# A change to a kernel

A Trainium2 kernel in raw Bass. Each change is traced through the code before it is run; then its result is given, and at the end why.

## The inputs

From the reference program:

~~~python
kernel_name = 'mk_hybrid_d2_jaxref_r8_5c1448'
~~~

The reference program's inputs, by name, type and shape:

~~~text
L0_attn_a_hidden_states: float32 [8, 256, 256]
L0_attn_a_q_a_w: float32 [192, 256]
L0_attn_a_q_a_ln_w: float32 [192]
L0_attn_a_q_b_w: float32 [3072, 192]
L0_attn_a_kv_a_w: float32 [128, 256]
L0_attn_a_kv_a_ln_w: float32 [64]
L0_attn_a_kv_b_w: float32 [4096, 64]
L0_attn_a_o_w: float32 [256, 2048]
L0_attn_b_Wq: float32 [256, 2048]
L0_attn_b_Wk: float32 [256, 2048]
L0_attn_b_Wv: float32 [256, 2048]
L0_attn_b_Wa: float32 [256, 16]
L0_attn_b_ba: float32 [16]
L0_attn_b_Wb: float32 [256, 16]
L0_attn_b_bb: float32 [16]
L0_attn_b_Wg: float32 [256, 2048]
L0_attn_b_Wo: float32 [2048, 256]
L0_attn_b_conv_q_w: float32 [2048, 1, 4]
L0_attn_b_conv_q_b: float32 [2048]
L0_attn_b_conv_k_w: float32 [2048, 1, 4]
L0_attn_b_conv_k_b: float32 [2048]
L0_attn_b_conv_v_w: float32 [2048, 1, 4]
L0_attn_b_conv_v_b: float32 [2048]
L0_attn_b_ln_w: float32 [128]
L0_attn_b_ln_b: float32 [128]
L0_ffn_weight: float32 [256, 256]
L0_ffn_bias: float32 [256]
L1_attn_a_Wq_a: float32 [256, 192]
L1_attn_a_q_norm_w: float32 [192]
L1_attn_a_Wq_b: float32 [192, 3072]
L1_attn_a_Wk_rope: float32 [256, 64]
L1_attn_a_Wkv_a: float32 [256, 64]
L1_attn_a_kv_norm_w: float32 [64]
L1_attn_a_Wkv_b: float32 [64, 4096]
L1_attn_a_Wo: float32 [2048, 256]
L1_attn_b_Wq: float32 [256, 256]
L1_attn_b_bq: float32 [256]
L1_attn_b_Wk: float32 [256, 256]
L1_attn_b_bk: float32 [256]
L1_attn_b_Wv: float32 [256, 256]
L1_attn_b_bv: float32 [256]
L1_attn_b_Wo: float32 [256, 256]
L1_attn_b_bo: float32 [256]
L1_ffn_ln1_w: float32 [256]
L1_ffn_ln2_w: float32 [256]
L1_ffn_Wq: float32 [256, 256]
L1_ffn_Wk: float32 [256, 256]
L1_ffn_Wv: float32 [256, 256]
L1_ffn_Wo: float32 [256, 256]
L1_ffn_A: float32 [256, 16]
L1_ffn_B: float32 [16, 1024]
L1_ffn_W_in_base: float32 [1024, 256]
L1_ffn_W_up_base: float32 [1024, 256]
L1_ffn_W_down: float32 [256, 1024]
~~~

## The kernel

This version passes the check below. Parts that the changes do not touch are left out, as marked.

~~~python
import concourse.bass as bass
from concourse import mybir
from collections import namedtuple
from contextlib import ExitStack
F32 = mybir.dt.float32
BF16 = mybir.dt.bfloat16
ALU = mybir.AluOpType
ACT = mybir.ActivationFunctionType
AX = mybir.AxisListType
P = 128
NB = 8
T = 256
NT = T // P
D = 256
KC = D // P
H = 16
MASKED = -1.0e30
HIGHEST = 3.0e38
class Signal:
    def __init__(self, ctx, nc, name, per):
        self.sem = ctx.enter_context(nc.semaphore(name))
        self.per, self.base = per, 0
    def prime(self, eng, iterations):
        eng.sem_inc(self.sem, iterations * self.per)
    def __call__(self, it, k):
        return self.sem, it * self.per + (self.base + 2 * self.per + k)
    def ran(self, iterations):
        self.base += iterations * self.per
class Core:
    def __init__(self, ctx, nc, ins):
        def sb(name, shape, dt=F32):
            return ctx.enter_context(nc.sbuf_tensor(name, shape, dt))
        self.nc, self.ins, self.ctx = nc, ins, ctx
        self.x = sb("x", [P, NB, NT, D])
        self.ident = sb("ident", [P, P])
# ... lines 36 to 46 left out
        self.banks = ctx.enter_context(nc.psum_tensor("bank", [P, 8, 512], F32))
        self.bank = [self.banks[:, i] for i in range(8)]
# ... lines 49 to 57 left out
        sig = lambda name, per: Signal(ctx, nc, name, per)
        self.ln_stats = sig("ln_stats", NT)
        self.ln_mv = sig("ln_mv", NT)
        self.ln_var = sig("ln_var", 1)
        self.ln_rstd = sig("ln_rstd", 1)
        self.ln_out = sig("ln_out", NT)
        self.xnT_in_psum = sig("xnT_in_psum", 1)
        self.xnT_ready = sig("xnT_ready", 1)
        self.x_updated = sig("x_updated", 1)
# ... lines 67 to 71 left out
class Overlay:
    def __init__(self, nc):
        self.nc = nc
        self.base = self.next = -(-nc.sbuf_base // 32) * 32
# ... lines 76 to 84 left out
        self.core, self.ctx, self.name, self.prefix = core, ctx, name, prefix
# ... lines 86 to 98 left out
def load_inputs_sp(core, sp):
    sp.dma_start(core.x[:, 0], core.ins["x"][0]).then_inc(core.first_tokens_in, 16)
    sp.dma_start(core.ident[:], core.ins["ident"][:]).then_inc(core.ident_in, 16)
# ... lines 102 to 128 left out
def ln_normalize_dve(core, dve, it, b):
# ... lines 130 to 132 left out
    for t in range(NT):
        nc.vector.tensor_scalar(core.xn[:, t], core.x[:, b, t], core.mean_var[:, t, 0:1],
                                core.rstd[:, t:t + 1], ALU.subtract,
                                ALU.mult).then_inc(core.ln_out.sem, 1)
# ... lines 137 to 145 left out
def transpose_tokens_pe(core, bank, src, ready, it):
    out = bank[:, :].rearrange("p (c t) -> p c t", c=KC)
    for t in range(NT):
        for c in range(KC):
            last = core.nc.tensor.transpose(out[:, c, t * P:(t + 1) * P], src[:, t, c * P:(c + 1) * P],
                                            core.ident[:])
    return last
QL = 192
QL1 = QL - P
CL = 64
R = 64
LAT = QL + CL + 2 * R
PAIRS = H // 2
class Mla:
    def __init__(self, ctx, core):
        nc = core.nc
        sig = lambda name, per: Signal(ctx, nc, name, per)
        self.lat_in_psum = sig("lat_in_psum", NT)
        self.lat_ready = sig("lat_ready", NT)
        self.squares_ready = sig("squares_ready", 2 * NT)
        self.ms_ready = sig("ms_ready", 1)
        self.ms_eps_ready = sig("ms_eps_ready", 1)
        self.rms_pow = sig("rms_pow", 1)
        self.rms_ready = sig("rms_ready", 1)
        self.norm_ready = sig("norm_ready", 2 * NT)
        self.kpe_products = sig("kpe_products", 2)
        self.kpe_ready = sig("kpe_ready", 1)
        self.latT_in_psum = sig("latT_in_psum", 2)
        self.latT_ready = sig("latT_ready", 2)
        self.v_ready = sig("v_ready", 1)
        self.q_in_psum = sig("q_in_psum", PAIRS)
        self.q_cos = sig("q_cos", PAIRS)
        self.q_sin = sig("q_sin", PAIRS)
        self.q_abs_ready = sig("q_abs_ready", PAIRS)
        self.q_rope_ready = sig("q_rope_ready", PAIRS)
        self.scores_in_psum = sig("a_scores_in_psum", H)
        self.max_ready = sig("a_max_ready", H)
        self.probs_ready = sig("a_probs_ready", H)
# ... lines 184 to 190 stand in the diff
        sem = lambda name: ctx.enter_context(nc.semaphore(name))
        self.small_in, self.queries_in, self.outputs_in = (sem("a_small_in"), sem("a_queries_in"),
                                                           sem("a_outputs_in"))
# ... lines 194 to 196 left out
        self.prep = [self.lat_in_psum, self.lat_ready, self.squares_ready, self.ms_ready,
                     self.ms_eps_ready, self.rms_pow, self.rms_ready, self.norm_ready,
                     self.kpe_products, self.kpe_ready, self.latT_in_psum, self.latT_ready,
# ... lines 200 to 209 stand in the diff
        sem = lambda name: ctx.enter_context(nc.semaphore(name))
        self.loaded, self.ones_set = sem("t_loaded"), sem("t_ones_set")
        self.w_in = sem("t_w_in")
# ... lines 213 to 225 left out
def mla_sublayer(core, g, tern, call, following, opening):
# ... lines 227 to 239 left out
    with ExitStack() as ctx:
        def sb(name, shape, dt=F32):
            return ctx.enter_context(nc.sbuf_tensor(f"{tag}{name}", shape, dt))
        w_lat = sb("w_lat", [P, KC, LAT])
        norm_w = sb("norm_w", [P, QL + CL])
# ... lines 245 to 248 left out
        k_nope = sb("k_nope", [P, H, CL])
        w_v = sb("w_v", [P, H, CL])
        w_o = sb("w_o", [P, H, D])
        lat = sb("lat", [P, NT, LAT])
        squares = sb("squares", [P, NT, QL + CL])
# ... lines 254 to 258 left out
        q_tok = sb("q_tok", [P, NT, QL])
        k_tok = sb("k_tok", [P, NT, CL + R])
# ... lines 261 to 270 left out
        wq0 = sb("wq0", [P, H, P])
        wq1 = sb("wq1", [P, H, P])
        w_out = sb("w_out", [P, PAIRS, D])
# ... lines 274 to 285 stand in the diff
        qT1 = sb("qT1", [P, 2, T])
        values = sb("values", [P, 2, NT, CL])
        q = sb("q", [P, 2, 2, T])
        q_pe0 = q[:].rearrange("p a b t -> p (a b t)").rearrange("p (h r) -> p h r", h=H)
        rope = sb("rope", [P, 2, 2, T])
        rope1, rope2 = rope[:, 0], rope[:, 1]
        q_pe1 = rope[0:QL1].rearrange("p a b t -> p (a b t)").rearrange("p (h r) -> p h r", h=H)
# ... lines 293 to 299 stand in the diff
        queries = [(q_nope, f"{tag}q_nope"), (k_nope[:], f"{tag}k_nope"), (q_pe0, f"{tag}q_pe0"),
                   (q_pe1, f"{tag}q_pe1"), (cosT[:], "cosT"), (sinT[:], "sinT")]
        outputs = [(w_v[:], "w_v"), (w_o[:], "w_o")]
        early_in = 16 * (len(early) + len(tables)) * (call + 1)
        queries_in, outputs_in = 16 * len(queries) * (call + 1), 16 * len(outputs) * (call + 1)
        b_prep, b_q, b_s, b_pT, b_o, b_y = (core.bank[0], core.bank[1], core.bank[3:5],
                                            [core.bank[5], core.bank[2]], core.bank[6],
                                            core.bank[7])
        b_qT1 = b_o[0:QL1, T:2 * T]
        PAIRS_ALL = NB * PAIRS
# ... lines 310 to 326 left out
        def ternary_bias_pool(pool, b):
            pool.wait_ge(*core.ln_out(ternary_at(b), NT))
            pool.wait_ge(tern.loaded, 16 if after_attention else 48)
            nc.gpsimd.tensor_tensor(core.x[:, b], core.x[:, b],
                                    t_bias[:].broadcast_to([P, NT, D]), ALU.add)\
# ... lines 332 to 340 left out
        def ternary_transposes_pe(pe, b):
            pe.wait_ge(*core.ln_out(ternary_at(b), NT))
            if after_attention and b == NB - 2:
                pe.wait_ge(*g.q_cos(0, PAIRS_ALL))
                pe.wait_ge(*g.q_sin(0, PAIRS_ALL))
                pe.wait_ge(*g.q_abs_ready(0, PAIRS_ALL))
# ... lines 347 to 352 left out
        def ternary_copy_act(act, b):
# ... lines 354 to 358 left out
            nc.scalar.copy(ternary_xnT(b)[:].rearrange("p c t -> p (c t)"), ternary_bank(b)[:, :])\
# ... lines 360 to 387 left out
        def ternary_weight_dve(dve):
            step = tern.weight_step
            dve.wait_ge(tern.sum_in_psum, 1)
            nc.vector.tensor_scalar(scale[:], b_y[:, 0:1], 1.0 / (D * D), None, ALU.mult)\
# ... lines 392 to 397 left out
            nc.vector.tensor_scalar(z, w[:], inv[:, 1:2], None, ALU.mult).then_inc(step, 1)
            dve.wait_ge(step, 4)
            nc.vector.tensor_scalar(up, z, 0.5, scale[:, 0:1], ALU.is_gt, ALU.mult)
            nc.vector.tensor_scalar(down, z, -0.5, scale[:, 0:1], ALU.is_lt, ALU.mult)\
# ... lines 402 to 408 left out
        def query_weights_pe(pe, half):
            pe.wait_ge(g.queries_in, queries_in)
            for c in range(2):
                rows = (P, QL1)[c]
                for j in range(8):
                    h = half * 8 + j
                    last = nc.tensor.matmul(core.bank[1 + 2 * half + c][0:rows, j * CL:(j + 1) * CL],
                                            q_nope[:, h, c * P:c * P + rows], k_nope[:, h],
                                            start=True, stop=True)
                last.then_inc(g.wq_in_psum, 1)
        def query_weights_dve(dve):
            for half in range(2):
                for c, dst in ((0, wq0), (1, wq1)):
                    rows = (P, QL1)[c]
                    dve.wait_ge(g.wq_in_psum, 4 * call + 2 * half + c + 1)
                    nc.vector.tensor_copy(
                        dst[0:rows, half * 8:half * 8 + 8, 0:CL],
                        core.bank[1 + 2 * half + c][0:rows].rearrange("p (h c) -> p h c", h=8))\
                        .then_inc(g.wq_ready, 1)
        def query_weights_pool(pool):
            pool.wait_ge(g.queries_in, queries_in)
            nc.gpsimd.tensor_copy(wq0[:, :, CL:P], q_pe0).then_inc(g.pe_copied, 1)
            pool.wait_ge(g.pe_copied, 2 * call + 1)
            nc.gpsimd.tensor_copy(wq1[0:QL1, :, CL:P], q_pe1).then_inc(g.pe_copied, 1)
            pool.wait_ge(g.pe_copied, 2 * call + 2)
        OUT_BANKS = (5, 6, 7, 2)
        def output_weights_pe(pe):
            pe.wait_ge(g.outputs_in, outputs_in)
            for n, bank in enumerate(OUT_BANKS):
                if bank == 7 and after_attention:
                    pe.wait_ge(tern.weight_step, 1)
                for j in range(4):
                    h = 4 * n + j
                    lo = CL * (h % 2)
                    last = nc.tensor.matmul(
                        core.bank[bank][lo:lo + CL, (j // 2) * D:(j // 2 + 1) * D], w_v[:, h],
                        w_o[:, h], start=True, stop=True)
                last.then_inc(g.w_out_in_psum, 1)
        def output_weights_act(act):
            if after_attention:
                act.wait_ge(tern.weight_step, WEIGHT_STEPS)
            for n, bank in enumerate(OUT_BANKS):
                act.wait_ge(g.w_out_in_psum, 4 * call + n + 1)
                nc.scalar.copy(w_out[:, 2 * n:2 * n + 2].rearrange("p a b -> p (a b)"),
# ... lines 453 to 457 left out
        def prep_rms_dve(dve, it):
# ... lines 459 to 461 left out
            nc.vector.tensor_tensor(ms[:], sumsq[:], ms_scale[:], ALU.mult)\
# ... lines 463 to 466 left out
        def prep_norm_dve(dve, it, tiles):
            for t in tiles:
# ... lines 469 to 472 left out
                nc.vector.scalar_tensor_tensor(
                    out=q_tok[:, t], in0=lat[:, t, 0:QL], scalar=inv_rms[:, t, 0:1],
                    in1=norm_w[:, 0:QL], op0=ALU.mult, op1=ALU.mult).then_inc(g.norm_ready.sem, 1)
                nc.vector.scalar_tensor_tensor(
                    out=k_tok[:, t, 0:CL], in0=lat[:, t, QL:QL + CL], scalar=inv_rms[:, t, 1:2],
                    in1=norm_w[:, QL:QL + CL], op0=ALU.mult, op1=ALU.mult)\
                    .then_inc(g.norm_ready.sem, 1)
        def prep_latent_pool(pool, it):
# ... lines 481 to 483 left out
            nc.gpsimd.tensor_tensor(k_t1[:], lat[:, :, QL + CL:QL + CL + R], cos_tok[:],
                                    ALU.mult).then_inc(g.kpe_products.sem, 1)
            nc.gpsimd.tensor_tensor(k_t2[:], lat[:, :, QL + CL + R:LAT], sin_tok[:],
                                    ALU.mult).then_inc(g.kpe_products.sem, 1)
            pool.wait_ge(*g.kpe_products(it, 2))
            pool.wait_ge(*g.latT_in_psum(it, 0))
            nc.gpsimd.tensor_tensor(k_tok[:, :, CL:CL + R], k_t1[:], k_t2[:], ALU.add)\
# ... lines 491 to 496 left out
            nc.gpsimd.tensor_tensor(inv_rms[:], inv_rms0[:], q_scale[:], ALU.mult)\
# ... lines 498 to 515 left out
        def prep_early_act(act, it):
# ... lines 517 to 519 left out
            nc.scalar.copy(core.xnT[:].rearrange("p c t -> p (c t)"), b_prep[:, :])\
                .then_inc(core.xnT_ready.sem, 1)
        def prep_lat_act(act, it, tiles):
            for t in tiles:
# ... lines 524 to 527 left out
                nc.scalar.copy(lat[:, t], b_prep[:, 0:LAT]).then_inc(g.lat_ready.sem, 1)
            for t in tiles:
                act.wait_ge(*g.lat_ready(it, t + 1))
                nc.scalar.activation(squares[:, t, 0:QL], lat[:, t, 0:QL], ACT.Square,
                                     accum_out=sumsq[:, t, 0:1]).then_inc(g.squares_ready.sem, 1)
                nc.scalar.activation(squares[:, t, QL:QL + CL], lat[:, t, QL:QL + CL], ACT.Square,
                                     accum_out=sumsq[:, t, 1:2]).then_inc(g.squares_ready.sem, 1)
        def prep_late_pe(pe, it):
# ... lines 536 to 539 left out
            for t in range(NT):
                nc.tensor.transpose(b_prep[:, t * P:(t + 1) * P], q_tok[:, t, 0:P], core.ident[:])
                last = nc.tensor.transpose(b_prep[:, T + t * P:T + (t + 1) * P], k_tok[:, t],
                                           core.ident[:])
            last.then_inc(g.latT_in_psum.sem, 1)
            for t in range(NT):
                last = nc.tensor.transpose(b_qT1[:, t * P:(t + 1) * P], q_tok[:, t, P:QL],
                                           core.ident[:])
            last.then_inc(g.latT_in_psum.sem, 1)
        def prep_late_act(act, it):
# ... lines 550 to 552 left out
            nc.scalar.copy(latT[:, half].rearrange("p a t -> p (a t)"), b_prep[:, :])\
                .then_inc(g.latT_ready.sem, 1)
            act.wait_ge(*g.latT_in_psum(it, 2))
            nc.scalar.copy(qT1[0:QL1, half], b_qT1).then_inc(g.latT_ready.sem, 1)
        def prep_late_dve(dve, it):
            dve.wait_ge(*g.norm_ready(it, 2 * NT))
            dve.wait_ge(*g.pv_in_psum(it, 0))
            nc.vector.tensor_copy(values[:, (it + 1) % 2], k_tok[:, :, 0:CL])\
                .then_inc(g.v_ready.sem, 1)
        def project_pe(pe, n):
            it, p = n // PAIRS, n % PAIRS
# ... lines 564 to 574 left out
        def rope_dve(dve, n):
            dve.wait_ge(*g.q_in_psum(0, n + 1))
            dve.wait_ge(*g.q_rope_ready(0, n))
            nc.vector.tensor_tensor(
                rope1[CL:P], b_q[CL:P, :].rearrange("p (j t) -> p j t", j=2),
                cosT[CL:P].rearrange("p (j t) -> p j t", j=1).broadcast_to([R, 2, T]),
                ALU.mult).then_inc(g.q_cos.sem, 1)
            for lo in (CL, CL + R // 2):
                rows, other = slice(lo, lo + 32), slice(lo ^ 32, (lo ^ 32) + 32)
                last = nc.vector.tensor_tensor(
                    rope2[other], b_q[rows, :].rearrange("p (j t) -> p j t", j=2),
                    sinT[rows].rearrange("p (j t) -> p j t", j=1).broadcast_to([32, 2, T]),
                    ALU.mult)
            last.then_inc(g.q_sin.sem, 1)
        def rope_pool(pool, n):
# ... lines 590 to 592 left out
            nc.gpsimd.tensor_tensor(q[CL:P, n % 2], rope1[CL:P], rope2[CL:P], ALU.add)\
                .then_inc(g.q_rope_ready.sem, 1)
        def abs_act(act, n):
            act.wait_ge(*g.q_in_psum(0, n + 1))
            act.wait_ge(*g.scores_in_psum(0, 2 * n - 2))
            nc.scalar.copy(q[0:CL, n % 2].rearrange("p j t -> p (j t)"), b_q[0:CL, :])\
                .then_inc(g.q_abs_ready.sem, 1)
        def scores_pe(pe, n, j):
            h, keys = 2 * n + j, latT[:, (n // PAIRS) % 2, 1]
# ... lines 602 to 610 left out
        def max_dve(dve, n, j):
            h = 2 * n + j
            dve.wait_ge(*g.scores_in_psum(0, h + 1))
            dve.wait_ge(*g.probsT_in_psum(0, h + 1 - AHEAD))
            for t, cols in enumerate((slice(0, P), slice(P, 3 * P))):
                last = masked_max_dve(core, probs[:, h % AHEAD, cols], b_s[j][:, cols], cols,
                                      nmax[:, h % AHEAD, t:t + 1])
            last.then_inc(g.max_ready.sem, 1)
        def exp_act(act, n, j):
            h = 2 * n + j
            act.wait_ge(*g.max_ready(0, h + 1))
            if j == 0:
                act.wait_ge(*g.recip_ready(0, n - 1))
            for t, cols in enumerate((slice(0, P), slice(P, 3 * P))):
                own = probs[:, h % AHEAD, cols]
                last = nc.scalar.activation(own, own, ACT.Exp, scale=-1.0,
                                            bias=nmax[:, h % AHEAD, t:t + 1],
                                            accum_out=sums[:, n % 2, j, t:t + 1])
            last.then_inc(g.probs_ready.sem, 1)
        def transposes_pe(pe, n, j):
            h = 2 * n + j
# ... lines 632 to 665 stand in the diff
                pe.wait_ge(*g.v_ready(it - 1, 1))
            pe.wait_ge(*g.probsT_ready(0, 2 * n + 2))
            pe.wait_ge(*g.oT_ready(0, n))
            for j in range(2):
                nc.tensor.matmul(b_o[CL * j:CL * (j + 1), 0:T], values[:, it % 2, 0],
                                 probsT[:, j, 0:T], start=True, stop=False,
                                 tile_position=(0, CL * j), skip_group_check=True)
            for j in range(2):
                last = nc.tensor.matmul(b_o[CL * j:CL * (j + 1), P:T], values[:, it % 2, 1],
                                        probsT[:, j, T:3 * P], start=False, stop=True,
                                        tile_position=(0, CL * j), skip_group_check=True)
# ... lines 677 to 688 stand in the diff
            if p == 0:
                pe.wait_ge(*core.x_updated(it, 0))
            for t in range(NT):
                last = nc.tensor.matmul(b_y[:, t * D:(t + 1) * D], oT[:, n % 2, t * P:(t + 1) * P],
                                        w_out[:, p], start=(p == 0 and t == 0),
                                        stop=(p == PAIRS - 1), skip_group_check=True)
            last.then_inc(g.y_done.sem, 1)
        def residual_dve(dve, it):
            dve.wait_ge(*g.y_done(it, PAIRS))
# ... lines 698 to 702 left out
        with nc.Block() as block:
            @block.sync
            def _(sp):
# ... lines 706 to 711 left out
                if after_attention:
                    sp.dma_start(core.mask[:], ins["mask"][:]).then_inc(core.mask_in, 16)
                    sp.dma_start(t_bias[:], ins["f0_b"].rearrange("(o n) d -> o n d", o=1)
                                 .broadcast_to([P, 1, D])).then_inc(tern.loaded, 16)
# ... lines 716 to 732 left out
            def _(pe):
# ... lines 734 to 747 left out
                    ternary_transposes_pe(pe, 1)
                    ternary_y_pe(pe, 1)
                query_weights_ready_pe(pe)
# ... lines 751 to 757 stand in the diff
                    if n < PAIRS_ALL:
                        scores_pe(pe, n, 0)
# ... lines 760 to 769 stand in the diff
                        if p in (2, 3):
                            prep_lat_pe(pe, it, [p - 2])
                        if p == 5:
# ... lines 773 to 778 left out
                    if stream_slot >= 0:
                        opening.pe(pe, stream_slot)
                    if last_slot == 1:
# ... lines 782 to 790 stand in the diff
                        opening.project_pe(pe, last_slot - 2)
                if after_attention:
                    pe.wait_ge(tern.added, NB - 1)
                    opening.kk_pe(pe, 0)
                    ternary_transposes_pe(pe, NB - 1)
                    ternary_y_pe(pe, NB - 1)
                    opening.n_pe(pe, 0)
            @block.vector
            def _(dve):
# ... lines 800 to 819 left out
                if not after_attention:
                    ternary_add_dve(dve, 1)
                rope_dve(dve, 0)
# ... lines 823 to 829 stand in the diff
                    if n < PAIRS_ALL:
                        max_dve(dve, n, 0)
                        max_dve(dve, n, 1)
                    if last_slot == 1:
                        ln_normalize_dve(core, dve, DELTA_AT, 0)
                    if it + 1 < NB and p == 1:
# ... lines 836 to 843 stand in the diff
                        if p == 5:
                            prep_norm_dve(dve, it, [1])
                            prep_late_dve(dve, it)
                    if n + 2 < PAIRS_ALL:
                        rope_dve(dve, n + 2)
                    if n < PAIRS_ALL:
# ... lines 850 to 862 left out
                    if last_slot == 0:
                        dve.wait_ge(tern.added, 1)
                        ln_stats_dve(core, dve, DELTA_AT, 0)
                    if last_slot == 2:
                        opening.set_up_dve(dve)
                    if 3 <= last_slot < PAIRS:
                        opening.taps_dve(dve, 0, last_slot - 3)
                    if last_slot == PAIRS:
# ... lines 871 to 877 stand in the diff
                    ln_normalize_dve(core, dve, ternary_at(NB - 1), NB - 1)
                    opening.decay_dve(dve, 0)
                    opening.last_dve(dve, 0)
# ... lines 881 to 883 left out
            def _(act):
                if after_attention:
                    core.xnT_ready.prime(act, 1)
                else:
                    act.dma_start(w_ste[:], tern.w_rows).then_inc(tern.loaded, 16)
                    act.dma_start(t_bias[:], ins["f0_b"].rearrange("(o n) d -> o n d", o=1)
                                  .broadcast_to([P, 1, D])).then_inc(tern.loaded, 16)
# ... lines 891 to 904 left out
                for n in range(PAIRS_ALL + 1):
                    it, p = n // PAIRS, n % PAIRS
                    last_slot = n - (NB - 1) * PAIRS if after_attention else -1
                    stream_slot = n - (NB - 1) * PAIRS if not after_attention else -1
                    if n < PAIRS_ALL:
                        exp_act(act, n, 0)
                        exp_act(act, n, 1)
                    if n + 2 < PAIRS_ALL:
# ... lines 913 to 922 left out
                    if stream_slot >= 0:
                        opening.act(act, stream_slot)
                    if last_slot == 1:
# ... lines 926 to 937 stand in the diff
                        opening.evacuate_act(act, last_slot - 2)
                if after_attention:
# ... lines 940 to 947 left out
            def _(pool):
# ... lines 949 to 969 left out
                for n in range(PAIRS_ALL):
                    it, p = n // PAIRS, n % PAIRS
                    pool.wait_ge(*g.q_rope_ready(0, min(n + 2, PAIRS_ALL)))
# ... lines 973 to 975 left out
                    if n + 2 < PAIRS_ALL:
# ... lines 977 to 980 left out
                    if n == (NB - 1) * PAIRS and after_attention:
                        ln_rstd_pool(core, pool, DELTA_AT)
                    if n == (NB - 1) * PAIRS + 1 and after_attention:
                        opening.set_up_pool(pool)
                    if ternary_in(it) is not None:
                        if p == 5:
# ... lines 987 to 994 stand in the diff
                    opening.silu(pool, 0, 2)
                    opening.silu(pool, 0, 3)
                    ln_rstd_pool(core, pool, ternary_at(NB - 1))
                    opening.silu(pool, 0, 4)
                    ternary_bias_pool(pool, NB - 1)
        if after_attention:
# ... lines 1001 to 1008 stand in the diff
UNITS = NB * CHUNKS
ALL_GROUPS = NB * GROUPS
LEVELS = 6
STEPS = LEVELS + 2
HALF = P // 2
# ... lines 1014 to 1020 left out
        sem = lambda name: ctx.enter_context(core.nc.semaphore(name))
# ... lines 1022 to 1062 left out
def delta_sublayer(core, mla, tern, w):
    nc, ins = core.nc, core.ins
    with ExitStack() as ctx:
# ... lines 1066 to 1085 left out
        b_proj, b_kk, b_y, b_o, b_qk, b_out = (core.bank[0], core.bank[1], core.bank[4],
# ... lines 1087 to 1099 left out
        def set_up_dve(dve):
            dve.wait_ge(core.ident_in, 16)
            nc.vector.tensor_copy(core.ident_bf[:], core.ident[:])
            nc.vector.memset(running[:, 0:1], 1.0)
            for r in range(2):
                rows = slice(r * HALF, (r + 1) * HALF)
                for n, factor in enumerate((-1.0, 1.0, 1.0, 2.0, 2.0)):
                    nc.vector.tensor_scalar(signs[rows, n * HALF:(n + 1) * HALF],
                                            core.ident[rows, rows], factor, None, ALU.mult)
# ... lines 1109 to 1113 left out
        def xnT_act(act, b, rounds):
# ... lines 1115 to 1117 left out
            nc.scalar.copy(core.xnT[:].rearrange("p c t -> p (c t)"), b_proj[:, :])\
# ... lines 1119 to 1136 left out
        def ab_raw_act(act):
            act.wait_ge(g.ab_in_psum, 1)
            nc.scalar.copy(alphaT[:], b_proj[0:H, 0:T])
            nc.scalar.copy(beta[:, 0].rearrange("p t h -> p (t h)"), b_proj[:, T:T + NT * H])\
                .then_inc(g.ab_raw, 1)
        def ab_act(act, b):
# ... lines 1143 to 1151 left out
            own = beta[:, b % 2].rearrange("p t h -> p (t h)")
            nc.scalar.activation(alphaT[:], b_qk[0:H, 0:T] if b > 0 else alphaT[:], ACT.Sigmoid,
                                 bias=b_a[:])
            nc.scalar.activation(own, b_qk[:, T:T + NT * H] if b > 0 else own, ACT.Sigmoid)\
                .then_inc(g.ab_ready, 1)
        def ab_dve(dve, b):
# ... lines 1158 to 1161 left out
            nc.vector.tensor_scalar(wide(nbeta[:, b % 2]), wide(beta[:, b % 2]), -1.0, None,
                                    ALU.mult).then_inc(g.beta_ready, 1)
            nc.vector.tensor_tensor_scan(running[:, 1:P + 1], alphaT[:, P:T], zeros[:], 1.0,
                                         ALU.mult, ALU.add).then_inc(g.running_ready, 1)
# ... lines 1166 to 1170 left out
        def alpha_sp(sp, u):
# ... lines 1172 to 1175 left out
            sp.dma_start(alpha[u % 2][:], rows.rearrange("(o h) t -> o h t", o=1)
                         .broadcast_to([P, GH, P])).then_inc(g.alpha_in[u % 2], 16)
            if c == 0:
                need(sp, g.kq_decayed, 2 * (u // 2))
                rows = running_d[b, grp * GH:(grp + 1) * GH]
                sp.dma_start(g_decay[:], rows.rearrange("(o h) t -> o h t", o=1)
                             .broadcast_to([P, GH, P + 1])).then_inc(g.running_in, 16)
# ... lines 1183 to 1197 left out
        def evacuate_act(act, q):
# ... lines 1199 to 1215 left out
            nc.scalar.copy(wide(raw[:, r % 2]), b_proj[:, :]).then_inc(g.proj_out, 1)
        def taps_dve(dve, G, r):
# ... lines 1218 to 1220 left out
            for d in range(1, TAPS):
                if d > 1:
                    dve.wait_ge(g.tap_done, 3 * (G * CONV + r) + d - 1)
                for j in range(2):
                    h = (G % GROUPS) * GH + 2 * (r % 2) + j
                    last = nc.vector.scalar_tensor_tensor(
                        out=convolved(G, r)[:, j, d:T], in0=raw[:, r % 2, j, 0:T - d],
                        scalar=taps[:, r // 2, h, 3 - d:4 - d], in1=convolved(G, r)[:, j, d:T],
                        op0=ALU.mult, op1=ALU.add)
# ... lines 1230 to 1236 left out
        def silu(eng, G, r):
# ... lines 1238 to 1249 left out
            else:
                nc.gpsimd.tensor_tensor((qT if r < 4 else vT)[G % 2][:, hp:hp + 2], convolved(G, r),
                                        sigm[:, r % 2], ALU.mult).then_inc(g.qkv_ready, 1)
# ... lines 1253 to 1303 left out
        def n_act(act, u):
            act.wait_ge(g.n_in_psum, u + 1)
            need(act, g.step_in_psum, STEPS * (u - 2) + LEVELS + 1)
            nc.scalar.copy(wide(n0[u % 2][:]), b_kk[:, :]).then_inc(g.n_ready, 1)
# ... lines 1308 to 1314 left out
        def k_act(act, u):
# ... lines 1316 to 1318 left out
            nc.scalar.copy(wide(k_tok[:]), b_kk[:, :]).then_inc(g.k_ready, 1)
# ... lines 1320 to 1324 left out
        def sb(name, shape, dt=F32):
            return ctx.enter_context(nc.sbuf_tensor(f"d_{name}", shape, dt))
# ... lines 1327 to 1343 left out
        o_n, oT, og = (sb(n, [P, GH, P]) for n in ("o_n", "oT", "og"))
# ... lines 1345 to 1356 left out
        def v_act(act, u):
# ... lines 1358 to 1360 left out
            nc.scalar.copy(wide(v_tok[:, u % 2]), b_qk[:, :]).then_inc(g.v_ready, 1)
# ... lines 1362 to 1444 left out
        def step_act(act, u, l):
            act.wait_ge(g.step_in_psum, STEPS * u + l + 1)
            if l < LEVELS - 1:
                nc.scalar.copy(power[:], b_step[:, :, 0:3 * P]).then_inc(g.step_out, 1)
# ... lines 1449 to 1456 left out
        def corner_pe(pe, u):
            pe.wait_ge(g.step_out, STEPS * u + LEVELS)
            for j in range(GH):
                pair, c = j // 2, j % 2
                cols = slice(3 * P + pair * HALF, 3 * P + (pair + 1) * HALF)
# ... lines 1462 to 1468 left out
        def corner_act(act, u):
            act.wait_ge(g.step_in_psum, STEPS * u + LEVELS + 1)
            nc.scalar.copy(corner[:], b_step[:, :, 3 * P:4 * P]).then_inc(g.step_out, 1)
        def join_pe(pe, u):
# ... lines 1473 to 1476 left out
            for j in range(GH):
                pair, c = j // 2, j % 2
                cols = half(pair)
# ... lines 1480 to 1503 left out
        def y_act(act, e):
# ... lines 1505 to 1507 left out
            nc.scalar.copy(wide(y[:]), b_y[:, :]).then_inc(g.y_ready, 1)
# ... lines 1509 to 1525 left out
        def state_act(act, e):
# ... lines 1527 to 1530 left out
            nc.scalar.copy(wide(state[:]), b_y[:, :]).then_inc(g.state_ready, 1)
# ... lines 1532 to 1805 left out
HD = D // H
GS = 4
# ... lines 1808 to 1812 left out
VW = 32
# ... lines 1814 to 1827 left out
OT_DEEP = 4
# ... lines 1829 to 1846 left out
class Small:
    def __init__(self, ctx, core):
        sem = lambda name: ctx.enter_context(core.nc.semaphore(name))
# ... lines 1850 to 1857 left out
        self.probs_ready = sem("probs_ready")
        self.probsT_in_psum = sem("probsT_in_psum")
        self.copied_act, self.copied_dve = sem("probsT_copied_act"), sem("probsT_copied_dve")
        self.pv_in_psum, self.turned = sem("spv_in_psum"), sem("s_turned")
        self.recip_ready, self.scaled = sem("s_recip_ready"), sem("s_scaled")
        self.oT_ready = sem("s_oT_ready")
# ... lines 1864 to 1890 left out
def small_stream(core, mla, tern, wf, wr, out):
    nc = core.nc
    with ExitStack() as ctx:
        def sb(name, shape, dt=F32):
            return ctx.enter_context(nc.sbuf_tensor(f"s_{name}", shape, dt))
# ... lines 1896 to 2035 left out
        def qk_act(act, j, r_):
            need(act, g.qk_in_psum, ROUNDS * j + r_ + 1)
            own_rows_act(act, j, r_, bank_of(j, r_)[:, 0:T])
            nc.scalar.copy(qk[:, j % 2, r_, 1], bank_of(j, r_)[:, T:2 * T]).then_inc(g.qk_ready, 1)
# ... lines 2040 to 2048 left out
        def rotate_dve(dve, j, r_):
# ... lines 2050 to 2055 left out
            nc.vector.tensor_tensor(sines[:], sines[:], wr.sin[:], ALU.mult).then_inc(g.sin_ready, 1)
# ... lines 2057 to 2151 left out
        def exp_act(act, s):
            for i in range(GS):
                for t, cols in ((0, slice(0, P)), (1, slice(P, 3 * P))):
                    need(act, g.max_ready, 2 * (GS * s + i) + t + 1)
                    own = probs[:, s % 2, i, cols]
                    last = nc.scalar.activation(own, own, ACT.Exp, scale=-1.0,
                                                bias=nmax[:, s % 2, t, i:i + 1])
                last.then_inc(g.probs_ready, 1)
        def transposes_pe(pe, s):
            for i in range(GS):
                need(pe, g.probs_ready, GS * s + i + 1)
                for n in range(3):
                    last = nc.tensor.transpose(heads[:, i, n * P:(n + 1) * P],
                                               probs[:, s % 2, i, n * P:(n + 1) * P], core.ident[:])
                last.then_inc(g.probsT_in_psum, 1)
        def copy_act(act, s):
            need(act, g.pv_in_psum, s)
            for i in (0, 2):
                need(act, g.probsT_in_psum, GS * s + i + 1)
                nc.scalar.copy(probsT[:, i], heads[:, i, 0:SCORE_COLS]).then_inc(g.copied_act, 1)
# ... lines 2172 to 2177 left out
        def pv_pe(pe, s):
            j, k = s // SETS, s % SETS
            need(pe, g.v_ready, j + 1)
            need(pe, g.copied_act, 2 * (s + 1))
            need(pe, g.copied_dve, 2 * (s + 1))
            need(pe, g.turned, s)
            side_free(pe, j, k)
            for i, h in enumerate(members(k)):
                nc.tensor.matmul(b_side[32 * i:32 * (i + 1), 0:T], v[:, j % 2, 0, h],
                                 probsT[:, i, 0:T], start=True, stop=False,
                                 tile_position=(0, 32 * i), skip_group_check=True)
            for i, h in enumerate(members(k)):
                last = nc.tensor.matmul(b_side[32 * i:32 * (i + 1), P:T], v[:, j % 2, 1, h],
                                        probsT[:, i, T:3 * P], start=False, stop=True,
                                        tile_position=(0, 32 * i), skip_group_check=True)
            last.then_inc(g.pv_in_psum, 1)
# ... lines 2194 to 2197 left out
        def oT_dve(dve, s):
            j, k = s // SETS, s % SETS
            cols = slice(HD * (k % 2), HD * (k % 2 + 1))
            need(dve, g.turned, s + 1)
            nc.vector.reciprocal(recip[:], blocks(turned[:])[:, :, HD:HD + 1])\
                .then_inc(g.recip_ready, 1)
            need(dve, g.recip_ready, s + 1)
            need(dve, g.oT_ready, s // 2)
            nc.vector.tensor_tensor(blocks(scaled[:])[:, :, cols], blocks(turned[:])[:, :, 0:HD],
                                    recip[:].broadcast_to([P, T // VW, HD]), ALU.mult)\
                .then_inc(g.scaled, 1)
            if k % 2 == 1:
                need(dve, g.scaled, s + 1)
                if is_ffn(j - OT_DEEP):
                    need(dve, g.mod_in_psum, RANK[j - OT_DEEP] + 1)
                elif is_rotary(j - OT_DEEP):
                    need(dve, g.y_steps, last_y(j - OT_DEEP))
                nc.vector.transpose(oT[:, j % OT_DEEP, k // 2], scaled[:]).then_inc(g.oT_ready, 1)
# ... lines 2216 to 2265 left out
        def hidden_dve(dve, j, step):
# ... lines 2267 to 2269 left out
            nc.vector.scalar_tensor_tensor(out=silu[:, f % 2], in0=gate_t[:, f % 2], scalar=1.0,
                                           in1=b_step[f % 2][:, T:2 * T], op0=ALU.add,
                                           op1=ALU.mult).then_inc(g.silu_ready, 1)
# ... lines 2273 to 2276 left out
            nc.vector.tensor_tensor(hidden[:, f % STEPS_DEEP], silu[:, f % 2], b_step[f % 2][:, 0:T],
                                    ALU.mult).then_inc(g.act_ready, 1)
# ... lines 2279 to 2385 left out
        probs = sb("probs", [P, 2, GS, SCORE_COLS])
        probsT = sb("probsT", [P, GS, SCORE_COLS])
        turned, scaled = sb("turned", [P, T]), sb("scaled", [P, T])
        recip = sb("recip", [P, T // VW, 1])
        oT = sb("oT", [P, OT_DEEP, KC, T])
# ... lines 2391 to 2499 left out
        core = Core(ctx, nc, ins)
# ... lines 2501 to 2509 left out
def layout(i):
# ... lines 2511 to 2542 left out
    own = np.zeros((4, 2, HD, 2), np.float32)
    own[:, 0, :, 0], own[:, 1, :, 1] = 1.0, 1.0
    own = own.reshape(P, 2)
# ... lines 2546 to 2603 left out
~~~

## The check

Each version is built for the chip and then run in the instruction-level simulator with its race detector on. The run must end, and the outputs must be finite and agree with the reference within bounds. A version can fail by a data race, a semaphore race, a deadlock, NaN or inf, wrong values, a read of memory that it has not written, or a refusal by the build. The simulator fills memory that was never written with NaN and refuses most reads of bytes that still belong to an earlier tile.

## Change 1, to the kernel above

~~~diff
--- before.py
+++ after.py
@@ -184,7 +184,7 @@
         self.probsT_in_psum = sig("a_probsT_in_psum", H)
         self.probsT_ready = sig("a_probsT_ready", H)
         self.recip_ready = sig("recip_ready", PAIRS)
-        self.recip_spread = sig("recip_spread", PAIRS)
+        self.probs_scaled = sig("a_probs_scaled", PAIRS)
         self.pv_in_psum = sig("pv_in_psum", PAIRS)
         self.oT_ready = sig("oT_ready", PAIRS)
         self.y_done = sig("y_done", PAIRS)
@@ -200,10 +200,10 @@
                      self.v_ready]
         self.loop = [self.q_in_psum, self.q_cos, self.q_sin, self.q_abs_ready, self.q_rope_ready,
                      self.scores_in_psum, self.max_ready, self.probs_ready, self.probsT_in_psum,
-                     self.probsT_ready, self.recip_ready, self.recip_spread, self.pv_in_psum,
+                     self.probsT_ready, self.recip_ready, self.probs_scaled, self.pv_in_psum,
                      self.oT_ready, self.y_done]
 SCORE_COLS = 3 * P
-AHEAD = 4
+AHEAD = 6
 class Ternary:
     def __init__(self, ctx, core):
         nc = core.nc
@@ -274,12 +274,12 @@
         z, up, down, wt = (w_out[:, 2 * n:2 * n + 2] for n in range(4))
         cosT = sb("cosT", [P, T])
         sinT = sb("sinT", [P, T])
-        area = sb("area", [P, H * QL])
-        q_nope = area[:].rearrange("p (h l) -> p h l", h=H)
+        area = sb("area", [P, H * QL + 2 * T])
+        q_nope = area[:, 0:H * QL].rearrange("p (h l) -> p h l", h=H)
         probs = area[:, 0:AHEAD * SCORE_COLS].rearrange("p (a k) -> p a k", a=AHEAD)
-        probsT = area[:, AHEAD * SCORE_COLS:AHEAD * SCORE_COLS + 8 * P].rearrange(
+        probsT = area[:, AHEAD * SCORE_COLS:(AHEAD + 2) * SCORE_COLS].rearrange(
             "p (j k) -> p j k", j=2)
-        oT = area[:, H * QL - 2 * T:H * QL].rearrange("p (j t) -> p j t", j=2)
+        oT = area[:, H * QL:H * QL + 2 * T].rearrange("p (j t) -> p j t", j=2)
         t_bias = sb("t_bias", [P, 1, D])
         w_ste = sb("t_w_ste", [P, KC, D])
         latT = sb("latT", [P, 2, 2, T])
@@ -293,7 +293,6 @@
         nmax = sb("nmax", [P, AHEAD, NT])
         sums = sb("sums", [P, 2, 2, NT])
         recip = sb("recip", [P, 2, 2, NT])
-        wide_recip = sb("wide_recip", [P, 2, NT, P])
         early = [(w_lat[:], "w_lat"), (norm_w[:], "norm_w")]
         tables = [(cos_tok[:], "cos_tok"), (sin_tok[:], "sin_tok"), (ms_scale[:], "ms_scale"),
                   (q_scale[:], "q_scale")]
@@ -632,34 +631,29 @@
             if h == 0:
                 pe.wait_ge(g.w_out_ready, staged)
             pe.wait_ge(*g.probsT_ready(0, h - 1))
-            if n < PAIRS_ALL:
-                pe.wait_ge(*g.probs_ready(0, h + 1))
-                for b in range(3):
-                    last = nc.tensor.transpose(b_pT[j][:, b * P:(b + 1) * P],
-                                               probs[:, h % AHEAD, b * P:(b + 1) * P],
-                                               core.ident[:])
-            if n > 0:
-                pe.wait_ge(*g.recip_spread(0, n))
-                last = nc.tensor.transpose(b_pT[j][:, 3 * P:4 * P], wide_recip[:, (n - 1) % 2, j],
+            pe.wait_ge(*g.probs_scaled(0, n + 1))
+            for b in range(3):
+                last = nc.tensor.transpose(b_pT[j][:, b * P:(b + 1) * P],
+                                           probs[:, h % AHEAD, b * P:(b + 1) * P],
                                            core.ident[:])
             last.then_inc(g.probsT_in_psum.sem, 1)
         def transposed_act(act, n, j):
             act.wait_ge(*g.probsT_in_psum(0, 2 * n + j + 1))
             act.wait_ge(*g.pv_in_psum(0, n))
-            act.wait_ge(*g.oT_ready(0, n - 1))
-            lo, hi = (0 if n < PAIRS_ALL else 3 * P), (4 * P if n > 0 else 3 * P)
-            nc.scalar.copy(probsT[:, j, lo:hi], b_pT[j][:, lo:hi]).then_inc(g.probsT_ready.sem, 1)
+            nc.scalar.copy(probsT[:, j], b_pT[j][:, 0:SCORE_COLS]).then_inc(g.probsT_ready.sem, 1)
         def recip_dve(dve, n):
             dve.wait_ge(*g.probs_ready(0, 2 * n + 2))
-            dve.wait_ge(*g.recip_spread(0, n - 1))
+            dve.wait_ge(*g.probs_scaled(0, n - 1))
             nc.vector.reciprocal(recip[:, n % 2], sums[:, n % 2]).then_inc(g.recip_ready.sem, 1)
-        def spread_pool(pool, n):
+        def scale_pool(pool, n):
             pool.wait_ge(*g.recip_ready(0, n + 1))
-            pool.wait_ge(*g.probsT_in_psum(0, 2 * n))
-            nc.gpsimd.tensor_copy(
-                wide_recip[:, n % 2].rearrange("p t (j c) -> p t j c", j=2),
-                recip[:, n % 2].rearrange("p j (t c) -> p t j c", c=1)
-                .broadcast_to([P, NT, 2, CL])).then_inc(g.recip_spread.sem, 1)
+            at = 2 * n % AHEAD
+            for t, cols in enumerate((slice(0, P), slice(P, 3 * P))):
+                own = probs[:, at:at + 2, cols]
+                last = nc.gpsimd.tensor_tensor(
+                    own, own, recip[:, n % 2, :, t:t + 1]
+                    .broadcast_to([P, 2, cols.stop - cols.start]), ALU.mult)
+            last.then_inc(g.probs_scaled.sem, 1)
         def pv_pe(pe, n):
             it = n // PAIRS
             if n % PAIRS == 0:
@@ -677,12 +671,8 @@
             last.then_inc(g.pv_in_psum.sem, 1)
         def oT_dve(dve, n):
             dve.wait_ge(*g.pv_in_psum(0, n + 1))
-            dve.wait_ge(*g.probsT_ready(0, 2 * n + 4))
             dve.wait_ge(*g.y_done(0, n - 1))
-            nc.vector.tensor_tensor(oT[:, n % 2].rearrange("p (t q) -> p t q", t=NT),
-                                    b_o[:, 0:T].rearrange("p (t q) -> p t q", t=NT),
-                                    probsT[:, :, 3 * P:4 * P], ALU.mult)\
-                .then_inc(g.oT_ready.sem, 1)
+            nc.vector.tensor_copy(oT[:, n % 2], b_o[:, 0:T]).then_inc(g.oT_ready.sem, 1)
         def project_out_pe(pe, n):
             it, p = n // PAIRS, n % PAIRS
             pe.wait_ge(*g.oT_ready(0, n + 1))
@@ -751,7 +741,7 @@
                 project_pe(pe, 0)
                 project_pe(pe, 1)
                 output_weights_pe(pe)
-                for n in range(PAIRS_ALL + 2):
+                for n in range(PAIRS_ALL + 3):
                     it, p = n // PAIRS, n % PAIRS
                     last_slot = n - (NB - 1) * PAIRS if after_attention else -1
                     stream_slot = n - (NB - 1) * PAIRS if not after_attention else -1
@@ -760,10 +750,10 @@
                         scores_pe(pe, n, 1)
                     if n + 2 < PAIRS_ALL:
                         project_pe(pe, n + 2)
-                    if 0 < n <= PAIRS_ALL:
-                        pv_pe(pe, n - 1)
-                    if n > 1:
-                        project_out_pe(pe, n - 2)
+                    if 1 < n <= PAIRS_ALL + 1:
+                        pv_pe(pe, n - 2)
+                    if n > 2:
+                        project_out_pe(pe, n - 3)
                     if it + 1 < NB:
                         if p == 1:
                             prep_early_pe(pe, it)
@@ -782,9 +772,9 @@
                         pe.wait_ge(*g.latT_ready(NB - 2, 2))
                         pe.wait_ge(tern.added, NB - 2)
                         opening.xnT_pe(pe, 0, 0)
-                    if n <= PAIRS_ALL:
-                        transposes_pe(pe, n, 0)
-                        transposes_pe(pe, n, 1)
+                    if 0 < n <= PAIRS_ALL:
+                        transposes_pe(pe, n - 1, 0)
+                        transposes_pe(pe, n - 1, 1)
                     if last_slot == 1:
                         opening.ab_pe(pe, 0)
                     if last_slot >= 2:
@@ -823,7 +813,7 @@
                 rope_dve(dve, 1)
                 if after_attention:
                     dve.wait_ge(core.mask_in, 16)
-                for n in range(PAIRS_ALL + 2):
+                for n in range(PAIRS_ALL + 3):
                     it, p = n // PAIRS, n % PAIRS
                     last_slot = n - (NB - 1) * PAIRS if after_attention else -1
                     stream_slot = n - (NB - 1) * PAIRS if not after_attention else -1
@@ -836,8 +826,8 @@
                         ln_normalize_dve(core, dve, mla_at(it + 1), it + 1)
                     if ternary_in(it) is not None and p == 6:
                         ln_normalize_dve(core, dve, ternary_at(ternary_in(it)), ternary_in(it))
-                    if n > 1:
-                        oT_dve(dve, n - 2)
+                    if n > 2:
+                        oT_dve(dve, n - 3)
                     if it + 1 < NB:
                         if p == 4:
                             prep_rms_dve(dve, it)
@@ -871,7 +861,7 @@
                         opening.ab_dve(dve, 0)
                         opening.silu(dve, 0, 0)
                         opening.silu(dve, 0, 1)
-                    if n > 1 and p == 1:
+                    if n > 2 and p == 2:
                         residual_dve(dve, it - 1)
                 if after_attention:
                     ternary_stats_dve(dve, NB - 1)
@@ -926,12 +916,16 @@
                         act.wait_ge(*g.lat_in_psum(NB - 2, NT))
                         act.wait_ge(tern.y_in_psum, NB - 2)
                         opening.xnT_act(act, 0, 0)
+                    if n == PAIRS_ALL:
+                        transposed_act(act, n - 1, 0)
+                        transposed_act(act, n - 1, 1)
                     if last_slot == PAIRS:
                         opening.ab_act(act, 0)
                         opening.sigmoid_act(act, 0, 0)
                         opening.sigmoid_act(act, 0, 1)
-                    transposed_act(act, n, 0)
-                    transposed_act(act, n, 1)
+                    if 0 < n < PAIRS_ALL:
+                        transposed_act(act, n - 1, 0)
+                        transposed_act(act, n - 1, 1)
                     if last_slot == 1:
                         opening.ab_raw_act(act)
                     if 2 <= last_slot < PAIRS:
@@ -987,8 +981,8 @@
                             ln_rstd_pool(core, pool, ternary_at(ternary_in(it)))
                         if p == 6:
                             ternary_bias_pool(pool, ternary_in(it))
-                    spread_pool(pool, n)
-                    pool.wait_ge(*g.recip_spread(0, n + 1))
+                    scale_pool(pool, n)
+                    pool.wait_ge(*g.probs_scaled(0, n + 1))
                     if n >= (NB - 1) * PAIRS and not after_attention:
                         opening.pool(pool, n - (NB - 1) * PAIRS)
                 if after_attention:
@@ -1001,8 +995,6 @@
             core.ln_ran(2 * NB + 1)
         for s in g.prep + g.loop:
             s.ran(NB)
-        g.probsT_in_psum.base += 2
-        g.probsT_ready.base += 2
 GH = 4
 GROUPS = H // GH
 CHUNKS = GROUPS * NT
~~~

### Trace

1. The diff, hunk by hunk.
   - `recip_spread` becomes `probs_scaled`, same `per` (PAIRS), and is replaced in `self.loop`.
   - AHEAD goes from 4 to 6.
   - `area` grows from 3072 to 3584 floats. probs is 0:2304, probsT 2304:3072, oT 3072:3584.
   - `wide_recip` is removed.
   - `transposes_pe` loses the reciprocal transposes and waits on `probs_scaled`. `transposed_act` loses its oT_ready wait.
   - `scale_pool` multiplies probs in place. `oT_dve` becomes a copy and loses a probsT_ready wait.
   - The PE and DVE loops run to PAIRS_ALL + 3. pv moves to n-2, project_out and oT to n-3, transposes to n-1, residual to p == 2.
   - ACT transposes are shifted, and stand ahead of `opening.ab_act` when n == 64. The two `base += 2` lines go.

2. Space. `area` adds 512 floats, 2048 bytes. `wide_recip` was 2*2*128 = 512 floats, 2048 bytes. `nmax` [P, 6, 2] adds 16 bytes. Growth is about 16 bytes; the total cannot be formed.

3. Does `area` alias itself badly? 6*384 = 2304 and 8*384 = 3072 = H*QL, so probs, probsT and oT are disjoint. probs and probsT cover q_nope, which PE reads for the query weights. DVE writes probs only after `scores_in_psum`, whose queries come from wq0 and wq1, copied after `wq_in_psum`. probsT is written after transposes of scaled probs. oT no longer covers q_nope. Closed.

4. Semaphore counts over one call. PE transposes run for n = 1..64, two each: 128 = NB*H. ACT copies 63 pairs by `0 < n < PAIRS_ALL` and one by `n == PAIRS_ALL`: 128. `ran(NB)` adds 8*16 = 128, so dropping `base += 2` is right. `scale_pool` runs 64 times, matching 8*8. pv runs for n = 2..65 and project_out and oT for n = 3..66: 64 each.

5. `scale_pool` operands. `at = 2*n % 6` is 0, 2, 4, so `at:at+2` never wraps and agrees with h % 6. `own` is [P, 2, 128] or [P, 2, 256]; recip is [P, 2, 1] broadcast to that. All are SBUF fp32, legal for GpSimd. The two instructions touch disjoint columns and the last increments. By the Trainium skill's GPSIMD page, each core takes its share in turn and completion needs all eight, so the last completion covers the first. The later `pool.wait_ge(*g.probs_scaled(0, n + 1))` follows.

6. Is the arithmetic the same? Sums index t = 0 belongs to columns 0:P (query tile 0) and t = 1 to P:3P (query tile 1). Query tokens lie on partitions before the transpose, so recip[p, j, t] is the right scalar. Transposed block 0 is key tile 0 by queries 0, block 1 key tile 0 by queries 1, block 2 key tile 1 by queries 1. `probsT[:, j, 0:T]` and `probsT[:, j, T:3P]` fit. Normalizing before the product gives the same value.

7. Ring reuse. max for h = 2n+1 waits for 2n-4 transposed heads, that is, head h-6 inclusive; PE did those in trip n-2. Pool's write of that slot precedes the transpose through `probs_scaled`. `recip_dve` n waits for n-1 scalings, so the pair n-2 reading `recip[n % 2]` is finished. `exp_act` n waits for n-1 reciprocals before reusing sums. Closed.

8. Waiting cycle, middle trip n = 20. PE issues scores(20), project(22), pv(18), project_out(17), transposes(19). pv(18) needs ACT's copies of pair 18 (ACT trip 19) and oT(17). DVE trip 20 does max(20), then oT(17), whose pv(17) was PE trip 19. project_out(17) needs that oT. transposes(19) needs scale(19), fed by recip(19) in DVE trip 19. ACT trip 20 copies pair 19, needing pv(18), issued before. No cycle.

9. First and last trips. n = 1: transposes(0) waits for `w_out_ready`, so bank 5 and bank 2 are free; pv(0) follows at n = 2 into bank 6. n = 64: transposes(63) needs scale(63) from Pool trip 63; ACT copies pair 63 before `ab_act`. n = 65: pv(63) needs oT(62), DVE trip 65. n = 66: oT(63), project_out(63), residual(7).

10. Residual. The last pair of batch 0, pair 7, projects at n = 10, p = 2; DVE calls residual_dve(0) at n = 10. project_out(8) at n = 11 waits for x_updated. At n = 2 the `n > 2` guard skips it. Ternary normalization stands at p == 6; the statistics call inside the loop is left out.

11. Does removing oT's probsT_ready wait expose bank 6? `b_qT1` is the other half of b_o, rows 0 to 63. If late preparation is at p == 5 in trip n, PE transposes into it after project_out(n-3), hence after oT(n-3). oT(n-2) runs in DVE trip n+1, after max(n+1), which waits for scores issued behind those transposes. PE against DVE is ordered. pv(n-1) waits for ACT's copies of pair n-1 in trip n, after the late copy if that copy keeps its place ahead of them.

12. ACT's read of `b_qT1` against DVE's oT(n-2) read is different: the old wait ordered them, and no printed line does now. Both only read, in the same bank and quadrants, so no value race exists. The Trainium skill's PSUM page says simultaneous reads collide too. In time, six transposes, new scores and the max instructions stand before the DVE read. This leaves a small risk of a bank-conflict report.

13. Extra trip side effects. `if last_slot >= 2` with `opening.project_pe(pe, last_slot - 2)` now reaches argument 8, formerly 7. ACT's in-loop evacuations stop at 5 in both versions. b_proj is one bank, so arguments 6 and 7 already exceeded the in-loop evacuations, which suggests a bound inside; `project_pe` is left out. `opening.pe` likewise receives slot 10, formerly at most 9, and its body is left out. An unbounded body could hang; the printed lines do not show one.

14. Weighing. Counts, layout, ring depth, arithmetic and trip order all close. The riskiest new access is Pool's in-place write of probs, closed by `pe.wait_ge(*g.probs_scaled(0, n + 1))` ahead of the transposes. What remains is the extra opening slot (a hang) and the unordered reads of bank 6 (a conflict report); neither is certain. The forecast is a pass, with moderate confidence.

Verdict before the run: it passes the check (chance of passing: 64 in 100).

### Result

The version failed with a data race.

~~~text
PsumBankConflict: PSUM bank conflict (core 0): DVE READ(bank) and the earlier Activation READ(bank) both use PSUM bank 6, partitions 0-31, and nothing orders them: the earlier instruction is Activation instruction #67 and engine DVE is only synchronized with Activation instructions through #64.
Prior Instruction I-4614 : ACT TensorCopy wait:S[latT_in_psum]>=6 out=[dt.float32@a0_qT1_set+256:[[512, 64], [1, 256]]] in=[dt.float32@bank_set+3328:[[4096, 64], [1, 256]]]  update:S[latT_ready]++1
Current Instruction I-2981 : DVE TensorCopy wait:S[y_done]>=18 out=[dt.float32@a0_area_set+3328:[[3584, 128], [1, 256]]] in=[dt.float32@bank_set+3072:[[4096, 128], [1, 256]]]  update:S[oT_ready]++1
~~~

## Trying a fix

Step 12 found it: ACT's `b_qT1` copy (#67, `latT_in_psum` at 6, batch 0) and DVE's `oT_dve` for n = 3 (`y_done` at 18) both read bank 6. The dropped `probsT_ready` wait leaves DVE synchronized only through #64. A repair restores it, capped at 128 heads.

~~~diff
--- before.py
+++ after.py
@@ -672,4 +672,5 @@
         def oT_dve(dve, n):
             dve.wait_ge(*g.pv_in_psum(0, n + 1))
+            dve.wait_ge(*g.probsT_ready(0, min(2 * n + 4, 2 * PAIRS_ALL)))
             dve.wait_ge(*g.y_done(0, n - 1))
             nc.vector.tensor_copy(oT[:, n % 2], b_o[:, 0:T]).then_inc(g.oT_ready.sem, 1)
~~~

For n = 3 the wait covers pair 4, which ACT copies in trip 5, likely behind the late copy. DVE asks in trip 6, and PE's transposes of pair 4 depend only on older `oT_dve` calls, so no cycle forms. The cap keeps n = 63 at 128 counts, all of which ACT makes. No space is added. The extra opening slots, and left-out ternary calls against the later residual, could still hide a second fault; a pass is more likely. Chance of passing: 80 in 100.

The patched version failed with a data race.

~~~text
PsumBankConflict: PSUM bank conflict (core 0): Activation READ(bank) and the earlier PE WRITE(bank) both use PSUM bank 0, partitions 0-31, and nothing orders them: the earlier instruction is PE instruction #1625 and engine Activation is only synchronized with PE instructions through #1621. Two engines may not access one 2048-byte PSUM bank within the same 32-partition quadrant at the same time, reads included and whether or not their bytes overlap (here partitions 0-127 on PE and 0-127 on Activation): the bank is one single-ported RAM per partition and the hardware does not arbitrate. On trn2 the NEFF runs to completion and NRT reports TRAINIUM_NC_ERROR_TYPE_PSUM_COLLISION (NRT_EXEC_COMPLETED_WITH_ERR, code 1004), a colliding read can return corrupted data and a colliding Activation or DVE write is mostly dropped; measured for every pairing of a PE write, an Activation read or write and a DVE read or write in one block, clean across quadrants and across banks. Order the two with a semaphore wait, or put them on different banks. (neuron-cc's scheduler fences such pairs, in a pass conc
~~~

### A second try, on top of the first

The bank 6 report is gone, and a fault it hid shows. The message is cut before the instruction names: ACT reads bank 0, is ordered through PE #1621, and PE has already written there in #1625. In the delta opening bank 0 is `b_proj`. Step 13 named the slip. `range(PAIRS_ALL + 3)` makes PE's `last_slot` reach 10, so `if last_slot >= 2` calls `opening.project_pe` with argument 8; before the change the last was 7. ACT gained no matching evacuation. Likely round 8 is projected again later, so the projection count runs one ahead and an evacuation passes before its own projection; the distance of four fits one projection. A repair has to end both slots at 9. Done where they are set, this also covers `opening.pe` and DVE's left-out stream calls.

~~~diff
--- before.py
+++ after.py
@@ -745,6 +745,7 @@
                 for n in range(PAIRS_ALL + 3):
                     it, p = n // PAIRS, n % PAIRS
-                    last_slot = n - (NB - 1) * PAIRS if after_attention else -1
-                    stream_slot = n - (NB - 1) * PAIRS if not after_attention else -1
+                    slot = n - (NB - 1) * PAIRS if n < PAIRS_ALL + 2 else -1
+                    last_slot = slot if after_attention else -1
+                    stream_slot = slot if not after_attention else -1
                     if n < PAIRS_ALL:
                         scores_pe(pe, n, 0)
@@ -817,6 +818,7 @@
                 for n in range(PAIRS_ALL + 3):
                     it, p = n // PAIRS, n % PAIRS
-                    last_slot = n - (NB - 1) * PAIRS if after_attention else -1
-                    stream_slot = n - (NB - 1) * PAIRS if not after_attention else -1
+                    slot = n - (NB - 1) * PAIRS if n < PAIRS_ALL + 2 else -1
+                    last_slot = slot if after_attention else -1
+                    stream_slot = slot if not after_attention else -1
                     if n < PAIRS_ALL:
                         max_dve(dve, n, 0)
~~~

Trip 66 now issues only the last output projection, `oT_dve` and residual; the openings get exactly the slots 0 to 9 that they had before the change. `opening.project_pe` stops at 7 and its count meets the evacuations again. No space or semaphore is added. The inference about round 8 rests on left-out lines, and an ordering in the delta opening or the small stream that leaned on the old, earlier transposes could still fail. A pass is somewhat more likely. Chance of passing: 66 in 100.

The patched version passed the check.

The run confirms both repairs together; it was not run on a chip. They cure the faults: `oT_dve` again waits for copies of the next pair, giving up that overlap. The round 8 account and the blame on delta guess at left-out lines. The place of ACT's late copy ahead of the pair copies also stands in left-out lines; only the runs bear it out. "has to end both slots at 9" is unproven. "depend only on older `oT_dve` calls" is false: `probs_scaled` is waited for too.

## Why change 1 failed

The deciding rule is in the message and in the Trainium skill's PSUM page: ScalarE and VectorE reads of one bank and quadrant must not coincide, even in disjoint columns. Before the change, `dve.wait_ge(*g.probsT_ready(0, 2 * n + 4))` was needed for the copied reciprocals and also held DVE's reads of `b_o` behind ACT's reads of `b_qT1`. The restored wait is a real ordering.

On a chip an overlap raises `PSUM_COLLISION` and mostly returns wrong data. Whether the two bank 6 reads overlap in time was not run.

The second fault falls under the same rule, with a PE write against an ACT read. Where an extra call raises a count early, a wait for that count may pass before the write that the reader expects. The old loop bound limited `opening.project_pe` through `if last_slot >= 2`. The longer loop added a call, and ending the slots where they ended before takes it away again. How the extra call shifts the order rests on left-out lines.

The trace in hindsight. Step 12 found the exact pair, then let it go: "In time, six transposes, new scores and the max instructions stand before the DVE read". Elapsed time was taken for order. A walk back through DVE's waits to the last ACT increment that they reach would have shown that none covers the late copy. "no value race exists" missed that colliding reads can return wrong data. Step 14 then ranked Pool's in-place write of probs as the riskiest new access, although its order was closed and that of the bank 6 reads was not.

Step 13 counted argument 8 of `opening.project_pe` correctly, but "suggests a bound inside" was a guess. After the first try the run failed on bank 0, and the patched version, which ends the slots at 9, passed.

To carry over. When a wait is deleted because its data dependency is gone, list every other access in the same PSUM bank and quadrant that it ordered, reads against reads included. Close each pair by a chain of remaining waits, never by how much work lies between. When a loop gains a trip, check every call in it whose guard is open at the top, and bound each one that must not run once more.
